# Re-planned step order, per-tile gather buffers and one fewer one-hot table in the DLRM tower kernel

A Trainium2 kernel in raw Bass, reviewed for correctness before it was run.

## The reference

~~~python
import numpy as np
import jax
import jax.numpy as jnp
def _softmax(x, axis=-1):
    return jax.nn.softmax(x, axis=axis)
def _gelu(x):
    return jax.nn.gelu(x, approximate=True)
def _silu(x):
    return jax.nn.silu(x)
def _sigmoid(x):
    return jax.nn.sigmoid(x)
def _layernorm(x, axis=-1, eps=1e-05):
    m = jnp.mean(x, axis=axis, keepdims=True)
    v = jnp.var(x, axis=axis, keepdims=True)
    return (x - m) / jnp.sqrt(v + eps)
def _scatter_add(tgt, idx, src, axis=0):
    return tgt.at[idx].add(src)
def _segment_sum(src, seg, n):
    return jax.ops.segment_sum(src, seg, n)
kernel_name = 'mk_dlrm_tower_d1_rec_r8_937e51'
def setup_inputs(seed: int=0):
    np.random.seed(seed)
    _w = jnp.asarray
    def _rec_inputs():
        import jax
        import jax.numpy as jnp
        _tk = jax.random.key(seed)
        ids = jnp.stack([jax.random.randint(jax.random.fold_in(_tk, 200 + f), (512,), 0, v, jnp.int32) for f, v in enumerate([1250, 1000, 1250, 125000, 12500, 1250, 1000, 1000, 12500, 12500, 1000, 1250, 12500, 1000, 12500, 1000, 1000, 1250, 12500, 12500, 1250, 1000, 1000, 12500, 1000, 1000])], axis=1)
        tbl_0 = 0.05 * jax.random.normal(jax.random.fold_in(_tk, 500 + 0), (1250, 128), jnp.float32)
        tbl_1 = 0.05 * jax.random.normal(jax.random.fold_in(_tk, 500 + 1), (1000, 128), jnp.float32)
        tbl_2 = 0.05 * jax.random.normal(jax.random.fold_in(_tk, 500 + 2), (1250, 128), jnp.float32)
        tbl_3 = 0.05 * jax.random.normal(jax.random.fold_in(_tk, 500 + 3), (125000, 128), jnp.float32)
        tbl_4 = 0.05 * jax.random.normal(jax.random.fold_in(_tk, 500 + 4), (12500, 128), jnp.float32)
        tbl_5 = 0.05 * jax.random.normal(jax.random.fold_in(_tk, 500 + 5), (1250, 128), jnp.float32)
        tbl_6 = 0.05 * jax.random.normal(jax.random.fold_in(_tk, 500 + 6), (1000, 128), jnp.float32)
        tbl_7 = 0.05 * jax.random.normal(jax.random.fold_in(_tk, 500 + 7), (1000, 128), jnp.float32)
        tbl_8 = 0.05 * jax.random.normal(jax.random.fold_in(_tk, 500 + 8), (12500, 128), jnp.float32)
        tbl_9 = 0.05 * jax.random.normal(jax.random.fold_in(_tk, 500 + 9), (12500, 128), jnp.float32)
        tbl_10 = 0.05 * jax.random.normal(jax.random.fold_in(_tk, 500 + 10), (1000, 128), jnp.float32)
        tbl_11 = 0.05 * jax.random.normal(jax.random.fold_in(_tk, 500 + 11), (1250, 128), jnp.float32)
        tbl_12 = 0.05 * jax.random.normal(jax.random.fold_in(_tk, 500 + 12), (12500, 128), jnp.float32)
        tbl_13 = 0.05 * jax.random.normal(jax.random.fold_in(_tk, 500 + 13), (1000, 128), jnp.float32)
        tbl_14 = 0.05 * jax.random.normal(jax.random.fold_in(_tk, 500 + 14), (12500, 128), jnp.float32)
        tbl_15 = 0.05 * jax.random.normal(jax.random.fold_in(_tk, 500 + 15), (1000, 128), jnp.float32)
        tbl_16 = 0.05 * jax.random.normal(jax.random.fold_in(_tk, 500 + 16), (1000, 128), jnp.float32)
        tbl_17 = 0.05 * jax.random.normal(jax.random.fold_in(_tk, 500 + 17), (1250, 128), jnp.float32)
        tbl_18 = 0.05 * jax.random.normal(jax.random.fold_in(_tk, 500 + 18), (12500, 128), jnp.float32)
        tbl_19 = 0.05 * jax.random.normal(jax.random.fold_in(_tk, 500 + 19), (12500, 128), jnp.float32)
        tbl_20 = 0.05 * jax.random.normal(jax.random.fold_in(_tk, 500 + 20), (1250, 128), jnp.float32)
        tbl_21 = 0.05 * jax.random.normal(jax.random.fold_in(_tk, 500 + 21), (1000, 128), jnp.float32)
        tbl_22 = 0.05 * jax.random.normal(jax.random.fold_in(_tk, 500 + 22), (1000, 128), jnp.float32)
        tbl_23 = 0.05 * jax.random.normal(jax.random.fold_in(_tk, 500 + 23), (12500, 128), jnp.float32)
        tbl_24 = 0.05 * jax.random.normal(jax.random.fold_in(_tk, 500 + 24), (1000, 128), jnp.float32)
        tbl_25 = 0.05 * jax.random.normal(jax.random.fold_in(_tk, 500 + 25), (1000, 128), jnp.float32)
        _rk = jax.random.fold_in(_tk, 7)
        r_dense_features = -0.000520686 + 1.00062 * jax.random.normal(jax.random.fold_in(_rk, 101), (512, 128), jnp.float32)
        W_top1 = 0.0405887 * jax.random.normal(jax.random.fold_in(_tk, 801), (607, 512), jnp.float32)
        W_top2 = 0.0441942 * jax.random.normal(jax.random.fold_in(_tk, 802), (512, 256), jnp.float32)
        W_top3 = 0.0625 * jax.random.normal(jax.random.fold_in(_tk, 803), (256, 1), jnp.float32)
        b_top1 = jnp.zeros((512,), jnp.float32)
        b_top2 = jnp.zeros((256,), jnp.float32)
        return (r_dense_features, ids, tbl_0, tbl_1, tbl_2, tbl_3, tbl_4, tbl_5, tbl_6, tbl_7, tbl_8, tbl_9, tbl_10, tbl_11, tbl_12, tbl_13, tbl_14, tbl_15, tbl_16, tbl_17, tbl_18, tbl_19, tbl_20, tbl_21, tbl_22, tbl_23, tbl_24, tbl_25, W_top1, b_top1, W_top2, b_top2, W_top3)
    r_dense_features, ids, tbl_0, tbl_1, tbl_2, tbl_3, tbl_4, tbl_5, tbl_6, tbl_7, tbl_8, tbl_9, tbl_10, tbl_11, tbl_12, tbl_13, tbl_14, tbl_15, tbl_16, tbl_17, tbl_18, tbl_19, tbl_20, tbl_21, tbl_22, tbl_23, tbl_24, tbl_25, W_top1, b_top1, W_top2, b_top2, W_top3 = _rec_inputs()
    def _L0_rec_setup():
        import jax, jax.numpy as jnp
        import numpy as np
        NUM_SPARSE = 26
        EMBED_DIM = 128
        BATCH = 2048
        key = jax.random.key(seed)
        k1, k2 = jax.random.split(key)
        dense_features = jax.random.normal(k1, (BATCH, EMBED_DIM), dtype=jnp.float32)
        sparse_features = jax.random.normal(k2, (BATCH, NUM_SPARSE, EMBED_DIM), dtype=jnp.float32)
        return {'dense_features': dense_features, 'sparse_features': sparse_features}
    _L0_rec_all = _L0_rec_setup()
    _L0_rec_in = {k: v for k, v in _L0_rec_all.items() if k in ()}
    del _L0_rec_all
    return {'r_dense_features': r_dense_features, 'ids': ids, 'tbl_0': tbl_0, 'tbl_1': tbl_1, 'tbl_2': tbl_2, 'tbl_3': tbl_3, 'tbl_4': tbl_4, 'tbl_5': tbl_5, 'tbl_6': tbl_6, 'tbl_7': tbl_7, 'tbl_8': tbl_8, 'tbl_9': tbl_9, 'tbl_10': tbl_10, 'tbl_11': tbl_11, 'tbl_12': tbl_12, 'tbl_13': tbl_13, 'tbl_14': tbl_14, 'tbl_15': tbl_15, 'tbl_16': tbl_16, 'tbl_17': tbl_17, 'tbl_18': tbl_18, 'tbl_19': tbl_19, 'tbl_20': tbl_20, 'tbl_21': tbl_21, 'tbl_22': tbl_22, 'tbl_23': tbl_23, 'tbl_24': tbl_24, 'tbl_25': tbl_25, 'W_top1': W_top1, 'b_top1': b_top1, 'W_top2': W_top2, 'b_top2': b_top2, 'W_top3': W_top3}
def reference(r_dense_features, ids, tbl_0, tbl_1, tbl_2, tbl_3, tbl_4, tbl_5, tbl_6, tbl_7, tbl_8, tbl_9, tbl_10, tbl_11, tbl_12, tbl_13, tbl_14, tbl_15, tbl_16, tbl_17, tbl_18, tbl_19, tbl_20, tbl_21, tbl_22, tbl_23, tbl_24, tbl_25, W_top1, b_top1, W_top2, b_top2, W_top3):
    import jax
    import jax.numpy as jnp
    def _L0_rec_ref(dense_features, sparse_features):
        import jax, jax.numpy as jnp
        import numpy as np
        NUM_SPARSE = 26
        EMBED_DIM = 128
        BATCH = 2048
        F = NUM_SPARSE + 1
        combined = jnp.concatenate([dense_features[:, None, :], sparse_features], axis=1)
        interactions = jnp.einsum('bfd,bgd->bfg', combined, combined)
        iu, ju = jnp.triu_indices(F, k=1)
        interactions_flat = interactions[:, iu, ju]
        return jnp.concatenate([dense_features, interactions_flat], axis=1)
    e = jnp.stack([tbl_0[ids[:, 0]], tbl_1[ids[:, 1]], tbl_2[ids[:, 2]], tbl_3[ids[:, 3]], tbl_4[ids[:, 4]], tbl_5[ids[:, 5]], tbl_6[ids[:, 6]], tbl_7[ids[:, 7]], tbl_8[ids[:, 8]], tbl_9[ids[:, 9]], tbl_10[ids[:, 10]], tbl_11[ids[:, 11]], tbl_12[ids[:, 12]], tbl_13[ids[:, 13]], tbl_14[ids[:, 14]], tbl_15[ids[:, 15]], tbl_16[ids[:, 16]], tbl_17[ids[:, 17]], tbl_18[ids[:, 18]], tbl_19[ids[:, 19]], tbl_20[ids[:, 20]], tbl_21[ids[:, 21]], tbl_22[ids[:, 22]], tbl_23[ids[:, 23]], tbl_24[ids[:, 24]], tbl_25[ids[:, 25]]], axis=1)
    z = _L0_rec_ref(r_dense_features, e)
    z = z.reshape(z.shape[0], -1)
    h = jnp.concatenate([z, r_dense_features], axis=1)
    h = jnp.maximum(h @ W_top1 + b_top1, 0.0)
    h = jnp.maximum(h @ W_top2 + b_top2, 0.0)
    y = h @ W_top3
    return y
_drawn_inputs = setup_inputs
def setup_inputs(seed=0):
    import zlib
    import numpy as np
    out = dict(_drawn_inputs(seed))
    spreads = {'b_top1': (0.0, 0.1), 'b_top2': (0.0, 0.1)}
    factors = {}
    for name, (base, spread) in spreads.items():
        noise = np.random.default_rng([zlib.crc32(name.encode()), seed]).standard_normal(out[name].shape)
        drawn = base * np.exp(spread * noise) if base else spread * noise
        out[name] = jnp.asarray(drawn.astype(out[name].dtype))
    for name, factor in factors.items():
        out[name] = (out[name] * factor).astype(out[name].dtype)
    return out
~~~

## The kernel before

This version passed the check below.

~~~python
from contextlib import ExitStack
import numpy as np
import concourse.bass as bass
from concourse import mybir
ALU = mybir.AluOpType
ACT = mybir.ActivationFunctionType
F32 = mybir.dt.float32
F32R = mybir.dt.float32r
I32 = mybir.dt.int32
U32 = mybir.dt.uint32
P = 128
BATCH, DIM, TABLES = 512, 128, 26
TILES = BATCH // P
FEATURES = TABLES + 1
H1, H2 = 512, 256
ROWS = [1250, 1000, 1250, 125000, 12500, 1250, 1000, 1000, 12500, 12500, 1000, 1250, 12500,
        1000, 12500, 1000, 1000, 1250, 12500, 12500, 1250, 1000, 1000, 12500, 1000, 1000]
ONEHOT = [1, 6, 7, 10, 13, 15, 16, 21, 22, 24, 25]
GATHERED = [t for t in range(TABLES) if t not in ONEHOT]
NOH, NG = len(ONEHOT), len(GATHERED)
CHUNKS = 8
PADDED_ROWS = P * CHUNKS
PARTS = 2
SLOT_FEATURE = [0] + [1 + t for t in ONEHOT] + [1 + t for t in GATHERED]
SLOTS = 32
REACH = FEATURES // 2
VECTORS = REACH + 1
QUADS = P // 4
UNITS = [(0, 8, 0), (8, 8, 1), (16, 8, 0), (24, 8, 1)]
REGION_BANKS = [2, 2]
BLOCKS = 4
CLASSES = -(-VECTORS // BLOCKS)
SCALAR_MOVES = (2, 3)
GROUP = 4
GROUPS = [list(range(g, min(g + GROUP, NG))) for g in range(0, NG, GROUP)]
RING = 4
GROUP_BEHIND = {1: 1, 3: 1, 4: 1, 6: 1, 7: 1, 9: 1, 10: 1}
LANDED_BEFORE_NEXT = (0, 1, 2, 3)
WARM_UP = 24
HALVES = 2
SPREAD_REGION = {"vector": 0, "scalar": 1}
SCALAR_CHUNKS = 1
FILL = 30
def class_vectors(k):
    return min(BLOCKS, VECTORS - BLOCKS * k)
def block_partitions(r):
    return 32 * sum(class_vectors(k) > r for k in range(CLASSES))
def plan_steps():
    groups = [("group", t, g) for t in range(TILES) for g in range(len(GROUPS))]
    def take(t, n):
        out = [x for x in groups[:n] if x[1] <= t]
        del groups[:len(out)]
        return out
    def front(i):
        return [("cast", i, 0)] if i < NOH else []
    def rest(i):
        return [("bcast", i), ("mark", i, 0), ("cast", i, 1), ("mark", i, 1)] if i < NOH else []
    steps = front(0) + rest(0) + front(1) + rest(1)
    for i in range(NOH):
        steps += front(i + 2) + [("onehot", i)] + rest(i + 2)
        if i == 0:
            steps.append(("dense",))
        steps += take(TILES, GROUP_BEHIND.get(i, 0))
    def grams(t):
        return take(t, len(GROUPS)) + [("gram", t, u) for u in range(len(UNITS))]
    def layers(t):
        return [("layer1", t, 0), ("layer1", t, 1), ("layer2", t)]
    steps += grams(0) + grams(1) + layers(0) + layers(1)
    steps += grams(2) + layers(2) + grams(3) + layers(3)
    return steps + [("turn",)]
STEPS = plan_steps()
def plan_ring():
    number, emptied_by = {}, {}
    for s in STEPS:
        if s[0] not in ("bcast", "cast", "mark", "gram"):
            number[s] = len(number)
            emptied_by[s] = "scalar"
            if s[0] == "layer2" or (s[0] == "layer1" and s[2] == 1) or (s[0] == "group" and s[1] > 1 and s[2] % 2):
                emptied_by[s] = "vector"
    return number, emptied_by
USE, EMPTIED_BY = plan_ring()
USES = sorted(USE, key=USE.get)
def emptied(engine, last_use):
    return sum(EMPTIED_BY[s] == engine for s in USES[:last_use + 1])
def build(nc, dense, ids_cols, ids_rows, tables, w_pairs, w_dense_a, w_dense_b, b1, w2, b2, w3, out):
    ctx = ExitStack()
    with ctx:
        def sb(name, shape, dt=F32):
            return ctx.enter_context(nc.sbuf_tensor(name, shape, dt))
        def sem(name):
            return ctx.enter_context(nc.semaphore(name))
        idx = sb("idx", [P, TILES * TABLES], I32)
        ids_in = sb("ids_in", [NOH, BATCH], I32)
        ids_r = sb("ids_r", [NOH, BATCH], F32R)
        pick = sb("pick", [NOH, NOH], F32R)
        row = sb("row", [P, CHUNKS])
        minus_row = sb("minus_row", [P, CHUNKS])
        ident = sb("ident", [P, P])
        dense_sb = sb("dense_sb", [P, TILES, DIM])
        gath = sb("gath", [P, 2, NG, DIM])
        xT = sb("xT", [P, TILES, QUADS, 4, SLOTS])
        table = sb("table", [P, 3, CHUNKS * DIM])
        parts = sb("parts", [P, 2, PARTS, CHUNKS * DIM], F32R)
        distance = sb("distance", [P, 2, BATCH])
        onehot = sb("onehot", [P, 2, CHUNKS, BATCH], F32R)
        overlaid = sb("overlaid", [P, REACH], I32)
        stage = sb("stage", [P, 2, 4, VECTORS, QUADS])
        pairs = sb("pairs", [P, 2, BLOCKS, P])
        wp = sb("wp", [P, BLOCKS, H1])
        wd = sb("wd", [P, 3, H1])
        denseT = sb("denseT", [P, BATCH])
        b1_sb = sb("b1_sb", [P, H1 // P])
        w2_sb = sb("w2_sb", [P, H1 // P, H2])
        b2_bc = sb("b2_bc", [P, H2])
        w3_bc = sb("w3_bc", [P, H2])
        h1T = sb("h1T", [P, 2, H1 // P, P])
        h2 = sb("h2", [P, H2])
        h2w = sb("h2w", [P, H2])
        y = sb("y", [P, TILES])
        y_rows = sb("y_rows", [TILES, P])
        bank = [ctx.enter_context(nc.psum_tensor(f"bank{i}", [P, 512], F32)) for i in range(RING)]
        gram = [ctx.enter_context(nc.psum_tensor(f"gram{i}", [P, 4 * banks, P], F32))
                for i, banks in enumerate(REGION_BANKS)]
        idx_loaded = sem("idx_loaded")
        ids_loaded = sem("ids_loaded")
        ids_rounded = sem("ids_rounded")
        pick_ready = sem("pick_ready")
        bcast_full = sem("bcast_full")
        table_loaded = [sem(f"table_loaded{i}") for i in range(NOH)]
        dense_loaded = sem("dense_loaded")
        wd_loaded = sem("wd_loaded")
        wp_loaded = sem("wp_loaded")
        b1_loaded = sem("b1_loaded")
        w2_loaded = sem("w2_loaded")
        b2_loaded = sem("b2_loaded")
        w3_loaded = sem("w3_loaded")
        rows_in = [[sem(f"rows_in{p}_{g}") for g in range(len(GROUPS))] for p in range(2)]
        ident_zeroed = sem("ident_zeroed")
        ident_ready = sem("ident_ready")
        row_ready = sem("row_ready")
        minus_row_ready = sem("minus_row_ready")
        pads_zeroed = sem("pads_zeroed")
        wd_summed = sem("wd_summed")
        distance_ready = sem("distance_ready")
        onehots_ready = {"scalar": sem("onehots_by_scalar"), "vector": sem("onehots_by_vector")}
        high_ready = sem("high_ready")
        parts_ready = sem("parts_ready")
        half_used = sem("half_used")
        bank_full = sem("bank_full")
        freed = {"scalar": sem("freed_by_scalar"), "vector": sem("freed_by_vector")}
        gram_full = sem("gram_full")
        base_copied = sem("base_copied")
        mask_filled = sem("mask_filled")
        mask_ready = sem("mask_ready")
        staged = sem("staged")
        moved = {"scalar": sem("moved_by_scalar"), "vector": sem("moved_by_vector")}
        denseT_copied = sem("denseT_copied")
        h2_biased = sem("h2_biased")
        y_ready = sem("y_ready")
        y_turned = sem("y_turned")
        y_stored = sem("y_stored")
        block = ctx.enter_context(nc.Block())
        @block.sync
        def _(sp):
            sp.dma_start(idx[:], ids_cols).then_inc(idx_loaded, 16)
            def load_table(i):
                if i >= 3:
                    sp.wait_ge(parts_ready, HALVES * (i - 2))
                sp.dma_start(table[:, i % 3, :], tables[ONEHOT[i]].rearrange("(p c) d -> p (c d)", c=CHUNKS)
                             ).then_inc(table_loaded[i], 16)
            load_table(0)
            load_table(1)
            sp.dma_start(dense_sb[:], dense).then_inc(dense_loaded, 16)
            load_table(2)
            sp.dma_start(wd[:, 0, :], w_dense_a).then_inc(wd_loaded, 16)
            sp.dma_start(wd[:, 1, :], w_dense_b).then_inc(wd_loaded, 16)
            for i in range(3, NOH):
                load_table(i)
            full = sum(block_partitions(r) == P for r in range(BLOCKS))
            last = block_partitions(BLOCKS - 1)
            sp.dma_start(wp[:, 0:full, :], w_pairs[:, 0:full, :]).then_inc(wp_loaded, 16)
            sp.dma_start(wp[0:last, full:BLOCKS, :], w_pairs[0:last, full:BLOCKS, :]).then_inc(wp_loaded, 16)
            sp.dma_start(b1_sb[:], b1).then_inc(b1_loaded, 16)
            sp.dma_start(w2_sb[:], w2).then_inc(w2_loaded, 16)
            sp.dma_start(b2_bc[:], b2.broadcast_to([P, H2])).then_inc(b2_loaded, 16)
            sp.dma_start(w3_bc[:], w3.broadcast_to([P, H2])).then_inc(w3_loaded, 16)
            sp.wait_ge(y_turned, 1)
            sp.dma_start(out.rearrange("(t p) o -> t (p o)", t=TILES), y_rows[:]).then_inc(y_stored, 16)
            sp.wait_ge(y_stored, 16)
        @block.gpsimd
        def _(pool):
            nc.gpsimd.memset(ident[:], 0.0).then_inc(ident_zeroed, 1)
            pool.wait_ge(ident_zeroed, 1)
            nc.gpsimd.affine_select(out=ident[:], in_=ident[:], compare_op=ALU.not_equal, fill=1.0, base=0,
                                    pattern=[[-1, P]], channel_multiplier=1).then_inc(ident_ready, 1)
            nc.gpsimd.iota(row[:], [[1, CHUNKS]], base=0, channel_multiplier=CHUNKS,
                           allow_small_or_imprecise_dtypes=True).then_inc(row_ready, 1)
            nc.gpsimd.iota(minus_row[:], [[-1, CHUNKS]], base=0, channel_multiplier=-CHUNKS,
                           allow_small_or_imprecise_dtypes=True).then_inc(minus_row_ready, 1)
            mask = overlaid[0:32, :]
            nc.gpsimd.memset(mask, 1).then_inc(mask_filled, 1)
            pool.wait_ge(mask_filled, 1)
            nc.gpsimd.affine_select(out=mask, in_=mask, compare_op=ALU.is_gt, fill=0.0, base=0,
                                    pattern=[[-1, REACH]], channel_multiplier=1).then_inc(mask_filled, 1)
            pool.wait_ge(mask_filled, 2)
            nc.gpsimd.affine_select(out=mask, in_=mask, compare_op=ALU.is_ge, fill=0.0, base=REACH,
                                    pattern=[[1, REACH]], channel_multiplier=-1).then_inc(mask_filled, 1)
            pool.wait_ge(idx_loaded, 16)
            for t in range(TILES):
                for g, group in enumerate(GROUPS):
                    if t >= 2:
                        pool.wait_ge(bank_full, USE[("group", t - 2, g)] + 1)
                    for s in group:
                        nc.gpsimd.indirect_dma_start(
                            gath[:, t % 2, s, :], None, tables[GATHERED[s]],
                            bass.IndirectOffsetOnAxis(
                                idx[:, t * TABLES + GATHERED[s]:t * TABLES + GATHERED[s] + 1].bitcast(U32), 0),
                        ).then_inc(rows_in[t % 2][g], 16)
                    if g in LANDED_BEFORE_NEXT:
                        pool.wait_ge(rows_in[t % 2][g], 16 * len(group) * (t // 2 + 1))
        def unit_columns(s, first, n):
            _, t, u = s
            first_quad, quads, region = UNITS[u]
            return (stage[:, t % 2, :, 0:n, first_quad:first_quad + quads],
                    gram[region][:, 0:quads, 0:4 * FEATURES].rearrange("p q (j c) -> p j c q", j=4)[:, :, first:first + n, :])
        def bcast_bank(i, engine):
            n = BATCH // P
            return gram[SPREAD_REGION[engine]][:, i % 2 * n:i % 2 * n + n, :].rearrange("p a b -> p (a b)")
        def half_chunks(half):
            n = CHUNKS // HALVES
            chunks = list(range(half * n, half * n + n))
            return chunks[:n - SCALAR_CHUNKS], chunks[n - SCALAR_CHUNKS:]
        def half_columns(half):
            n = CHUNKS * DIM // HALVES
            return slice(half * n, half * n + n)
        def moves(t, classes):
            for k in classes:
                for j in range(4):
                    n = class_vectors(k)
                    yield (pairs[32 * k:32 * k + 32, t % 2, 0:n, QUADS * j:QUADS * j + QUADS],
                           stage[32 * j:32 * j + 32, t % 2, j, BLOCKS * k:BLOCKS * k + n, :])
        def feature_bank(s):
            src = bank[USE[s] % RING]
            if s[0] == "dense":
                return (xT[:, :, :, :, 0].rearrange("p t q j -> p t j q"),
                        src[:].rearrange("p (t j q) -> p t j q", t=TILES, j=4))
            if s[0] == "onehot":
                return (xT[:, :, :, :, 1 + s[1]].rearrange("p t q j -> p t j q"),
                        src[:].rearrange("p (t j q) -> p t j q", t=TILES, j=4))
            _, t, g = s
            s0, n = 1 + NOH + GROUPS[g][0], len(GROUPS[g])
            return (xT[:, t, :, :, s0:s0 + n].rearrange("p q j s -> p s j q"),
                    src[:, 0:n * P].rearrange("p (s j q) -> p s j q", s=n, j=4))
        def hidden(s):
            _, t, half = s
            for n in range(H1 // P // HALVES):
                c = half * (H1 // P // HALVES) + n
                yield h1T[:, t % 2, c, :], bank[USE[s] % RING][:, n * P:(n + 1) * P], b1_sb[:, c:c + 1]
        @block.scalar
        def _(act):
            act.dma_start(ids_in[:], ids_rows).then_inc(ids_loaded, 16)
            act.wait_ge(ident_ready, 1)
            nc.scalar.copy(pick[:], ident[0:NOH, 0:NOH]).then_inc(pick_ready, 1)
            act.wait_ge(ids_loaded, 16)
            nc.scalar.copy(ids_r[:], ids_in[:]).then_inc(ids_rounded, 1)
            act.wait_ge(minus_row_ready, 1)
            for s in STEPS:
                if s in USE and EMPTIED_BY[s] == "scalar":
                    act.wait_ge(bank_full, USE[s] + 1)
                if s[0] == "cast":
                    _, i, half = s
                    act.wait_ge(table_loaded[i], 16)
                    if i >= 2:
                        if half == 0:
                            act.wait_ge(half_used, i - 1)
                        else:
                            act.wait_ge(bank_full, USE[("onehot", i - 2)] + 1)
                    c = half_columns(half)
                    nc.scalar.copy(parts[:, i % 2, 0, c], table[:, i % 3, c]).then_inc(high_ready, 1)
                elif s[0] == "mark":
                    _, i, half = s
                    if half == 0:
                        act.wait_ge(bcast_full, i + 1)
                    for k, c in enumerate(half_chunks(half)[1]):
                        n = (HALVES * i + half) * SCALAR_CHUNKS + k
                        if n >= 2:
                            act.wait_ge(onehots_ready["scalar"], n - 1)
                        nc.scalar.activation(distance[:, n % 2, :], bcast_bank(i, "scalar"), ACT.Abs,
                                             bias=minus_row[:, c:c + 1]).then_inc(distance_ready, 1)
                        act.wait_ge(distance_ready, n + 1)
                        nc.scalar.activation(onehot[:, i % 2, c, :], distance[:, n % 2, :], ACT.Relu, bias=1.0,
                                             scale=-1.0).then_inc(onehots_ready["scalar"], 1)
                elif s[0] == "gram":
                    n = len(UNITS) * s[1] + s[2]
                    act.wait_ge(gram_full, n + 1)
                    t, u = s[1:]
                    if t >= 2 and u == 0:
                        act.wait_ge(moved["vector"], t - 1)
                    dst, src = unit_columns(s, REACH, VECTORS)
                    nc.scalar.copy(dst, src).then_inc(base_copied, 1)
                    if u == len(UNITS) - 1:
                        if t >= 2:
                            act.wait_ge(bank_full, USE[("layer1", t - 2, 1)] + 1)
                        act.wait_ge(staged, n + 1)
                        for dst, src in moves(t, SCALAR_MOVES):
                            last = nc.scalar.copy(dst, src)
                        last.then_inc(moved["scalar"], 1)
                elif s[0] == "layer1" and EMPTIED_BY[s] == "scalar":
                    if s == ("layer1", 0, 0):
                        act.wait_ge(b1_loaded, 16)
                    if s[1] >= 2:
                        act.wait_ge(bank_full, USE[("layer2", s[1] - 2)] + 1)
                    for dst, src, bias in hidden(s):
                        last = nc.scalar.activation(dst, src, ACT.Relu, bias=bias)
                    last.then_inc(freed["scalar"], 1)
                elif s[0] == "turn":
                    nc.scalar.copy(y_rows[:], bank[USE[s] % RING][0:TILES, 0:P]).then_inc(y_turned, 1)
                elif s in USE and EMPTIED_BY[s] == "scalar":
                    if s[0] == "dense":
                        nc.scalar.copy(denseT[:], bank[USE[s] % RING][:]).then_inc(denseT_copied, 1)
                    dst, src = feature_bank(s)
                    nc.scalar.copy(dst, src).then_inc(freed["scalar"], 1)
        @block.vector
        def _(dve):
            nc.vector.memset(xT[:, :, :, :, FEATURES:SLOTS], 0.0).then_inc(pads_zeroed, 1)
            dve.wait_ge(row_ready, 1)
            dve.wait_ge(mask_filled, 3)
            for j in range(1, 4):
                nc.vector.tensor_copy(overlaid[32 * j:32 * j + 32, :], overlaid[0:32, :]).then_inc(mask_ready, 1)
            for s in STEPS:
                if s in USE and EMPTIED_BY[s] == "vector":
                    dve.wait_ge(bank_full, USE[s] + 1)
                if s[0] == "cast":
                    _, i, half = s
                    dve.wait_ge(high_ready, HALVES * i + half + 1)
                    c = half_columns(half)
                    nc.vector.tensor_tensor(parts[:, i % 2, 1, c], table[:, i % 3, c],
                                            parts[:, i % 2, 0, c].bitcast(F32), ALU.subtract).then_inc(parts_ready, 1)
                elif s[0] == "mark":
                    _, i, half = s
                    if half == 0:
                        dve.wait_ge(bcast_full, i + 1)
                    for c in half_chunks(half)[0]:
                        last = nc.vector.tensor_scalar(onehot[:, i % 2, c, :], bcast_bank(i, "vector"),
                                                       row[:, c:c + 1], None, ALU.is_equal)
                    last.then_inc(onehots_ready["vector"], 1)
                elif s[0] == "gram":
                    n = len(UNITS) * s[1] + s[2]
                    if n == 0:
                        dve.wait_ge(mask_ready, 3)
                    t, u = s[1:]
                    dve.wait_ge(base_copied, n + 1)
                    dst, src = unit_columns(s, 0, REACH)
                    mask = overlaid[:].unsqueeze(1).unsqueeze(3).broadcast_to([P, 4, REACH, UNITS[u][1]])
                    nc.vector.copy_predicated(dst, mask, src).then_inc(staged, 1)
                    if u == len(UNITS) - 1:
                        if t >= 2:
                            dve.wait_ge(bank_full, USE[("layer1", t - 2, 1)] + 1)
                        dve.wait_ge(staged, n + 1)
                        for dst, src in moves(t, [k for k in range(CLASSES) if k not in SCALAR_MOVES]):
                            last = nc.vector.tensor_copy(dst, src)
                        last.then_inc(moved["vector"], 1)
                elif s[0] == "layer1" and EMPTIED_BY[s] == "vector":
                    if s == ("layer1", 0, 1):
                        dve.wait_ge(b1_loaded, 16)
                    if s[1] >= 2:
                        dve.wait_ge(bank_full, USE[("layer2", s[1] - 2)] + 1)
                    for dst, src, bias in hidden(s):
                        last = nc.vector.tensor_scalar(dst, src, bias, 0.0, ALU.add, ALU.max)
                    last.then_inc(freed["vector"], 1)
                elif s[0] == "layer2":
                    t = s[1]
                    if t == 0:
                        dve.wait_ge(b2_loaded, 16)
                        dve.wait_ge(w3_loaded, 16)
                    else:
                        dve.wait_ge(y_ready, t)
                    nc.vector.tensor_tensor(h2[:], bank[USE[s] % RING][:, 0:H2], b2_bc[:], ALU.add
                                            ).then_inc(freed["vector"], 1)
                    dve.wait_ge(freed["vector"], emptied("vector", USE[s]))
                    nc.vector.scalar_tensor_tensor(out=h2w[:], in0=h2[:], scalar=0.0, in1=w3_bc[:], op0=ALU.max,
                                                   op1=ALU.mult, accum_out=y[:, t:t + 1]).then_inc(y_ready, 1)
                elif s in USE and EMPTIED_BY[s] == "vector":
                    dst, src = feature_bank(s)
                    nc.vector.tensor_copy(dst, src).then_inc(freed["vector"], 1)
                if s == ("dense",):
                    dve.wait_ge(wd_loaded, 32)
                    nc.vector.tensor_tensor(wd[:, 2, :], wd[:, 0, :], wd[:, 1, :], ALU.add).then_inc(wd_summed, 1)
        @block.tensor
        def _(pe):
            def wait_emptied(last_use):
                for engine in freed:
                    if emptied(engine, last_use):
                        pe.wait_ge(freed[engine], emptied(engine, last_use))
            pe.wait_ge(ident_ready, 1)
            for _ in range(WARM_UP):
                nc.tensor.transpose(bank[0][:, 0:P], ident[:], ident[:])
            for s in STEPS:
                if s in USE:
                    dst = bank[USE[s] % RING]
                    if USE[s] >= RING:
                        wait_emptied(USE[s] - RING)
                if s[0] == "bcast":
                    i = s[1]
                    if i == 0:
                        pe.wait_ge(pick_ready, 1)
                        pe.wait_ge(ids_rounded, 1)
                    for engine in SPREAD_REGION:
                        last = nc.tensor.matmul(bcast_bank(i, engine), pick[:, i:i + 1].broadcast_to([NOH, P]),
                                                ids_r[:], start=True, stop=True)
                    last.then_inc(bcast_full, 1)
                if s[0] == "dense":
                    pe.wait_ge(dense_loaded, 16)
                    for t in range(TILES):
                        last = nc.tensor.transpose(dst[:, t * P:(t + 1) * P], dense_sb[:, t, :], ident[:])
                    last.then_inc(bank_full, 1)
                elif s[0] == "onehot":
                    i = s[1]
                    for c in range(CHUNKS):
                        if c % (CHUNKS // HALVES) == 0:
                            half = HALVES * i + c // (CHUNKS // HALVES)
                            pe.wait_ge(onehots_ready["scalar"], SCALAR_CHUNKS * (half + 1))
                            pe.wait_ge(onehots_ready["vector"], half + 1)
                            pe.wait_ge(parts_ready, half + 1)
                        for part in range(PARTS):
                            last = nc.tensor.matmul(dst[:], parts[:, i % 2, part, c * DIM:(c + 1) * DIM],
                                                    onehot[:, i % 2, c, :],
                                                    start=(c == 0 and part == 0),
                                                    stop=(c == CHUNKS - 1 and part == PARTS - 1))
                        if c == CHUNKS // HALVES - 1:
                            last.then_inc(half_used, 1)
                    last.then_inc(bank_full, 1)
                elif s[0] == "group":
                    _, t, g = s
                    pe.wait_ge(rows_in[t % 2][g], 16 * len(GROUPS[g]) * (t // 2 + 1))
                    for n, slot in enumerate(GROUPS[g]):
                        last = nc.tensor.transpose(dst[:, n * P:(n + 1) * P], gath[:, t % 2, slot, :], ident[:])
                    last.then_inc(bank_full, 1)
                elif s[0] == "gram":
                    _, t, u = s
                    n = len(UNITS) * t + u
                    if n == 0:
                        pe.wait_ge(pads_zeroed, 1)
                    if u == 0:
                        wait_emptied(max(USE[x] for x in USE if x[0] in ("dense", "onehot") or
                                         (x[0] == "group" and x[1] == t)))
                    first_quad, quads, region = UNITS[u]
                    earlier = [m for m in range(n) if UNITS[m % len(UNITS)][2] == region]
                    if earlier:
                        pe.wait_ge(staged, earlier[-1] + 1)
                    for q in range(quads):
                        quad = xT[:, t, first_quad + q, :, :]
                        last = nc.tensor.matmul(gram[region][:, q, 0:4 * FEATURES], quad, quad[:, :, 0:FEATURES],
                                                start=True, stop=True)
                    last.then_inc(gram_full, 1)
                elif s[0] == "layer1":
                    _, t, half = s
                    if t == 0:
                        pe.wait_ge(wd_summed, 1)
                        pe.wait_ge(denseT_copied, 1)
                        pe.wait_ge(wp_loaded, 32)
                    if (t, half) == (TILES - 1, 0):
                        for _ in range(FILL):
                            nc.tensor.transpose(dst[:, 0:P], ident[:], ident[:])
                    for engine in moved:
                        pe.wait_ge(moved[engine], t + 1)
                    for n in range(H1 // P // HALVES):
                        h = slice((half * (H1 // P // HALVES) + n) * P, (half * (H1 // P // HALVES) + n + 1) * P)
                        to = dst[:, n * P:(n + 1) * P]
                        nc.tensor.matmul(to, wd[:, 2, h], denseT[:, t * P:(t + 1) * P], start=True, stop=False)
                        for r in range(BLOCKS):
                            k = block_partitions(r)
                            last = nc.tensor.matmul(to, wp[0:k, r, h], pairs[0:k, t % 2, r, :],
                                                    start=False, stop=(r == BLOCKS - 1))
                    last.then_inc(bank_full, 1)
                elif s[0] == "layer2":
                    t = s[1]
                    if t == 0:
                        pe.wait_ge(w2_loaded, 16)
                    for c in range(H1 // P):
                        if c % (H1 // P // HALVES) == 0:
                            half = ("layer1", t, c // (H1 // P // HALVES))
                            pe.wait_ge(freed[EMPTIED_BY[half]], emptied(EMPTIED_BY[half], USE[half]))
                        last = nc.tensor.matmul(dst[:, 0:H2], h1T[:, t % 2, c, :], w2_sb[:, c, :],
                                                start=(c == 0), stop=(c == H1 // P - 1))
                    last.then_inc(bank_full, 1)
                elif s[0] == "turn":
                    pe.wait_ge(y_ready, TILES)
                    nc.tensor.matmul(dst[0:TILES, 0:P], y[:], ident[:], start=True, stop=True).then_inc(bank_full, 1)
def pair_rows():
    first = np.cumsum([0] + [FEATURES - 1 - f for f in range(FEATURES - 1)])
    rows = np.full((P, BLOCKS), -1)
    for m in range(VECTORS):
        for slot in range(FEATURES):
            column = m if m < slot <= m + REACH and m < REACH else m + REACH
            if (slot - column) % FEATURES in range(1, REACH + 1):
                lo, hi = sorted((SLOT_FEATURE[slot], SLOT_FEATURE[column]))
                rows[32 * (m // BLOCKS) + slot, m % BLOCKS] = DIM + first[lo] + hi - lo - 1
    assert sorted(rows[rows >= 0]) == list(range(DIM, DIM + FEATURES * REACH))
    return rows
def kernel(**inputs):
    import concourse.bacc as bacc
    from concourse.bass_utils import run_bass_kernel_spmd
    w1 = np.asarray(inputs["W_top1"])
    ids = np.asarray(inputs["ids"])
    rows = pair_rows()
    w_pairs = np.zeros((P, BLOCKS, H1), w1.dtype)
    w_pairs[rows >= 0] = w1[rows[rows >= 0]]
    arrays = {
        "dense": np.asarray(inputs["r_dense_features"]).reshape(TILES, P, DIM).transpose(1, 0, 2),
        "ids_cols": ids.reshape(TILES, P, TABLES).transpose(1, 0, 2).reshape(P, TILES * TABLES),
        "ids_rows": ids.T[ONEHOT],
        **{f"tbl_{t}": np.asarray(inputs[f"tbl_{t}"]) for t in GATHERED},
        **{f"tbl_{t}": np.pad(np.asarray(inputs[f"tbl_{t}"]), ((0, PADDED_ROWS - ROWS[t]), (0, 0))) for t in ONEHOT},
        "w_pairs": w_pairs,
        "w_dense_a": w1[:DIM],
        "w_dense_b": w1[-DIM:],
        "b1": np.asarray(inputs["b_top1"]).reshape(H1 // P, P).T,
        "w2": np.asarray(inputs["W_top2"]).reshape(H1 // P, P, H2).transpose(1, 0, 2),
        "b2": np.asarray(inputs["b_top2"]).reshape(1, H2),
        "w3": np.asarray(inputs["W_top3"]).reshape(1, H2),
    }
    arrays = {f"in_{k}": np.ascontiguousarray(v) for k, v in arrays.items()}
    nc = bacc.Bacc("TRN2", target_bir_lowering=False, num_devices=1)
    aps = {k[3:]: nc.dram_tensor(k, v.shape, mybir.dt.from_np(v.dtype), kind="ExternalInput").ap()
           for k, v in arrays.items()}
    out = nc.dram_tensor("out", (BATCH, 1), F32, kind="ExternalOutput").ap()
    build(nc, aps["dense"], aps["ids_cols"], aps["ids_rows"], [aps[f"tbl_{t}"] for t in range(TABLES)],
          aps["w_pairs"], aps["w_dense_a"], aps["w_dense_b"], aps["b1"], aps["w2"], aps["b2"], aps["w3"], out)
    return run_bass_kernel_spmd(nc, [arrays], core_ids=[0]).results[0]["out"]
~~~

## The change

The change moves table 25 from the one-hot matmul path to the gather path. It gives each batch tile its own gather buffer and semaphores, so GpSimd no longer waits for transposes before refilling a slot. Start-up rounding of `pick` and `ids_r` moves from ScalarE to VectorE, with the pad memset split around it. The gather groups and layers of the later tiles are interleaved, and the warm-up and filler transposes are shortened and moved, so that TensorE stays busy.

~~~diff
--- before.py
+++ after.py
@@ -14,9 +14,9 @@
 FEATURES = TABLES + 1
 H1, H2 = 512, 256
 ROWS = [1250, 1000, 1250, 125000, 12500, 1250, 1000, 1000, 12500, 12500, 1000, 1250, 12500,
         1000, 12500, 1000, 1000, 1250, 12500, 12500, 1250, 1000, 1000, 12500, 1000, 1000]
-ONEHOT = [1, 6, 7, 10, 13, 15, 16, 21, 22, 24, 25]
+ONEHOT = [1, 6, 7, 10, 13, 15, 16, 21, 22, 24]
 GATHERED = [t for t in range(TABLES) if t not in ONEHOT]
 NOH, NG = len(ONEHOT), len(GATHERED)
 CHUNKS = 8
 PADDED_ROWS = P * CHUNKS
@@ -33,15 +33,15 @@
 SCALAR_MOVES = (2, 3)
 GROUP = 4
 GROUPS = [list(range(g, min(g + GROUP, NG))) for g in range(0, NG, GROUP)]
 RING = 4
-GROUP_BEHIND = {1: 1, 3: 1, 4: 1, 6: 1, 7: 1, 9: 1, 10: 1}
-LANDED_BEFORE_NEXT = (0, 1, 2, 3)
-WARM_UP = 24
+GROUP_BEHIND = {1: 1, 2: 1, 3: 1, 4: 1, 6: 1, 7: 1, 8: 1, 9: 1}
+LANDED_BEFORE_NEXT = 3
+WARM_UP = 9
 HALVES = 2
 SPREAD_REGION = {"vector": 0, "scalar": 1}
 SCALAR_CHUNKS = 1
-FILL = 30
+FILL = 10
 def class_vectors(k):
     return min(BLOCKS, VECTORS - BLOCKS * k)
 def block_partitions(r):
     return 32 * sum(class_vectors(k) > r for k in range(CLASSES))
@@ -54,20 +54,23 @@
     def front(i):
         return [("cast", i, 0)] if i < NOH else []
     def rest(i):
         return [("bcast", i), ("mark", i, 0), ("cast", i, 1), ("mark", i, 1)] if i < NOH else []
-    steps = front(0) + rest(0) + front(1) + rest(1)
+    steps = [("bcast", 0), ("mark", 0, 0), ("cast", 0, 0), ("mark", 0, 1), ("cast", 0, 1)]
+    steps += front(1) + rest(1)
     for i in range(NOH):
         steps += front(i + 2) + [("onehot", i)] + rest(i + 2)
         if i == 0:
             steps.append(("dense",))
         steps += take(TILES, GROUP_BEHIND.get(i, 0))
     def grams(t):
-        return take(t, len(GROUPS)) + [("gram", t, u) for u in range(len(UNITS))]
-    def layers(t):
-        return [("layer1", t, 0), ("layer1", t, 1), ("layer2", t)]
-    steps += grams(0) + grams(1) + layers(0) + layers(1)
-    steps += grams(2) + layers(2) + grams(3) + layers(3)
+        return [("gram", t, u) for u in range(len(UNITS))]
+    def layer1(t):
+        return [("layer1", t, 0), ("layer1", t, 1)]
+    steps += take(1, 2 * len(GROUPS)) + grams(0) + grams(1)
+    steps += layer1(0) + take(2, 4) + [("layer2", 0)] + grams(2)
+    steps += take(3, 2) + layer1(1) + take(3, 1) + [("layer2", 1)] + take(3, 1) + grams(3)
+    steps += layer1(2) + [("layer1", 3, 0), ("layer2", 2), ("layer1", 3, 1), ("layer2", 3)]
     return steps + [("turn",)]
 STEPS = plan_steps()
 def plan_ring():
     number, emptied_by = {}, {}
@@ -96,9 +99,9 @@
         row = sb("row", [P, CHUNKS])
         minus_row = sb("minus_row", [P, CHUNKS])
         ident = sb("ident", [P, P])
         dense_sb = sb("dense_sb", [P, TILES, DIM])
-        gath = sb("gath", [P, 2, NG, DIM])
+        gath = sb("gath", [P, TILES, NG, DIM])
         xT = sb("xT", [P, TILES, QUADS, 4, SLOTS])
         table = sb("table", [P, 3, CHUNKS * DIM])
         parts = sb("parts", [P, 2, PARTS, CHUNKS * DIM], F32R)
         distance = sb("distance", [P, 2, BATCH])
@@ -133,9 +136,9 @@
         b1_loaded = sem("b1_loaded")
         w2_loaded = sem("w2_loaded")
         b2_loaded = sem("b2_loaded")
         w3_loaded = sem("w3_loaded")
-        rows_in = [[sem(f"rows_in{p}_{g}") for g in range(len(GROUPS))] for p in range(2)]
+        rows_in = [[sem(f"rows_in{p}_{g}") for g in range(len(GROUPS))] for p in range(TILES)]
         ident_zeroed = sem("ident_zeroed")
         ident_ready = sem("ident_ready")
         row_ready = sem("row_ready")
         minus_row_ready = sem("minus_row_ready")
@@ -207,18 +210,15 @@
                                     pattern=[[1, REACH]], channel_multiplier=-1).then_inc(mask_filled, 1)
             pool.wait_ge(idx_loaded, 16)
             for t in range(TILES):
                 for g, group in enumerate(GROUPS):
-                    if t >= 2:
-                        pool.wait_ge(bank_full, USE[("group", t - 2, g)] + 1)
                     for s in group:
                         nc.gpsimd.indirect_dma_start(
-                            gath[:, t % 2, s, :], None, tables[GATHERED[s]],
+                            gath[:, t, s, :], None, tables[GATHERED[s]],
                             bass.IndirectOffsetOnAxis(
                                 idx[:, t * TABLES + GATHERED[s]:t * TABLES + GATHERED[s] + 1].bitcast(U32), 0),
-                        ).then_inc(rows_in[t % 2][g], 16)
-                    if g in LANDED_BEFORE_NEXT:
-                        pool.wait_ge(rows_in[t % 2][g], 16 * len(group) * (t // 2 + 1))
+                        ).then_inc(rows_in[t][g], 16)
+                    pool.wait_ge(rows_in[t][g], 16 * LANDED_BEFORE_NEXT)
         def unit_columns(s, first, n):
             _, t, u = s
             first_quad, quads, region = UNITS[u]
             return (stage[:, t % 2, :, 0:n, first_quad:first_quad + quads],
@@ -258,12 +258,8 @@
                 yield h1T[:, t % 2, c, :], bank[USE[s] % RING][:, n * P:(n + 1) * P], b1_sb[:, c:c + 1]
         @block.scalar
         def _(act):
             act.dma_start(ids_in[:], ids_rows).then_inc(ids_loaded, 16)
-            act.wait_ge(ident_ready, 1)
-            nc.scalar.copy(pick[:], ident[0:NOH, 0:NOH]).then_inc(pick_ready, 1)
-            act.wait_ge(ids_loaded, 16)
-            nc.scalar.copy(ids_r[:], ids_in[:]).then_inc(ids_rounded, 1)
             act.wait_ge(minus_row_ready, 1)
             for s in STEPS:
                 if s in USE and EMPTIED_BY[s] == "scalar":
                     act.wait_ge(bank_full, USE[s] + 1)
@@ -321,9 +317,14 @@
                     dst, src = feature_bank(s)
                     nc.scalar.copy(dst, src).then_inc(freed["scalar"], 1)
         @block.vector
         def _(dve):
-            nc.vector.memset(xT[:, :, :, :, FEATURES:SLOTS], 0.0).then_inc(pads_zeroed, 1)
+            dve.wait_ge(ident_ready, 1)
+            nc.vector.tensor_copy(pick[:], ident[0:NOH, 0:NOH]).then_inc(pick_ready, 1)
+            nc.vector.memset(xT[:, 0, :, :, FEATURES:SLOTS], 0.0).then_inc(pads_zeroed, 1)
+            dve.wait_ge(ids_loaded, 16)
+            nc.vector.tensor_copy(ids_r[:], ids_in[:]).then_inc(ids_rounded, 1)
+            nc.vector.memset(xT[:, 1:TILES, :, :, FEATURES:SLOTS], 0.0).then_inc(pads_zeroed, 1)
             dve.wait_ge(row_ready, 1)
             dve.wait_ge(mask_filled, 3)
             for j in range(1, 4):
                 nc.vector.tensor_copy(overlaid[32 * j:32 * j + 32, :], overlaid[0:32, :]).then_inc(mask_ready, 1)
@@ -408,8 +409,11 @@
                     for engine in SPREAD_REGION:
                         last = nc.tensor.matmul(bcast_bank(i, engine), pick[:, i:i + 1].broadcast_to([NOH, P]),
                                                 ids_r[:], start=True, stop=True)
                     last.then_inc(bcast_full, 1)
+                    if i == 0:
+                        for _ in range(FILL):
+                            nc.tensor.transpose(bank[0][:, 0:P], ident[:], ident[:])
                 if s[0] == "dense":
                     pe.wait_ge(dense_loaded, 16)
                     for t in range(TILES):
                         last = nc.tensor.transpose(dst[:, t * P:(t + 1) * P], dense_sb[:, t, :], ident[:])
@@ -431,17 +435,17 @@
                             last.then_inc(half_used, 1)
                     last.then_inc(bank_full, 1)
                 elif s[0] == "group":
                     _, t, g = s
-                    pe.wait_ge(rows_in[t % 2][g], 16 * len(GROUPS[g]) * (t // 2 + 1))
+                    pe.wait_ge(rows_in[t][g], 16 * len(GROUPS[g]))
                     for n, slot in enumerate(GROUPS[g]):
-                        last = nc.tensor.transpose(dst[:, n * P:(n + 1) * P], gath[:, t % 2, slot, :], ident[:])
+                        last = nc.tensor.transpose(dst[:, n * P:(n + 1) * P], gath[:, t, slot, :], ident[:])
                     last.then_inc(bank_full, 1)
                 elif s[0] == "gram":
                     _, t, u = s
                     n = len(UNITS) * t + u
                     if n == 0:
-                        pe.wait_ge(pads_zeroed, 1)
+                        pe.wait_ge(pads_zeroed, 2)
                     if u == 0:
                         wait_emptied(max(USE[x] for x in USE if x[0] in ("dense", "onehot") or
                                          (x[0] == "group" and x[1] == t)))
                     first_quad, quads, region = UNITS[u]
@@ -458,11 +462,8 @@
                     if t == 0:
                         pe.wait_ge(wd_summed, 1)
                         pe.wait_ge(denseT_copied, 1)
                         pe.wait_ge(wp_loaded, 32)
-                    if (t, half) == (TILES - 1, 0):
-                        for _ in range(FILL):
-                            nc.tensor.transpose(dst[:, 0:P], ident[:], ident[:])
                     for engine in moved:
                         pe.wait_ge(moved[engine], t + 1)
                     for n in range(H1 // P // HALVES):
                         h = slice((half * (H1 // P // HALVES) + n) * P, (half * (H1 // P // HALVES) + n + 1) * P)
~~~

## The check

The check is the build for the chip, then a run in the instruction-level simulator with its race detector on. The run must end, and the outputs must be finite and agree with the reference within bounds. The ways it can end:

A. it passes
B. a data race: two accesses to the same memory (SBUF, PSUM or DRAM) that nothing orders, a PSUM bank conflict among them
C. a semaphore race: a wait that different increments can meet, or an increment or clear that is not ordered with a wait and can change what the wait sees
D. deadlock or hang: instructions wait on each other for ever, whether the build finds the cycle, the simulator stops, or the run times out
E. NaN or inf turns up in an output or on the way
F. wrong values: finite, but they differ from the reference by more than the check allows
G. a read of memory that was never written or still holds another tile's data, or an access out of bounds
H. the build refuses the kernel: no space, an operand or instruction that the hardware rules do not allow, or a check of the builder such as low-precision accumulation
I. the chip stops the program with an error

## The review, before the run

**Step plan.** `NOH` is 10, `NG` is 16, and there are four groups of four per tile. `GROUP_BEHIND` takes eight groups, which are all of tiles 0 and 1. `take(1, 2 * len(GROUPS))` then returns nothing. `take(2, 4)` takes tile 2, and `take(3, 2)`, `take(3, 1)`, `take(3, 1)` take tile 3. All 16 groups are placed before their grams. Ring uses run 0 to 39 with `turn` last.

**Deadlock.** ScalarE, VectorE and TensorE walk the same `STEPS`, and their waits on one another name the same or an earlier step, except that ScalarE at `("cast", i + 2, 0)` waits for the first half of `("onehot", i)`, the next step, which does not need that cast. PE at `("layer1", 1, 0)` (use 28) waits for use 24 to be emptied. `gram(3,3)` waits for `layer1(1,1)` (use 29), which PE has already issued. The start-up chain ident → `pick` and `ids_r` on VectorE → `bcast` 0 → marks has no cycle.

**Reused buffers.**
- `pairs` is guarded by `bank_full` of `layer1(t-2,1)`.
- `h1T` is guarded by `layer2(t-2)`, uses 25 and 31. Both precede `layer1` of tiles 2 and 3.
- `stage` is guarded by `moved["vector"]`, by `gram_full`, which PE raises for tile t after its wait for `moved["scalar"]` at `layer1` of tile t-2, and, for VectorE's writes, by ScalarE order through `base_copied`.
- `gath` is written once per tile, so dropping the reuse wait is sound.

**PSUM.** The filler transposes write `bank[0]` before `("onehot", 0)`, its first user, and nothing reads them. `bcast` i+2 follows `onehot` i, which waits for both engines' marks. Gram regions wait on `staged`.

**Pads and start-up.** There are two `pads_zeroed` increments and PE waits for 2. `pick_ready` and `ids_rounded` still guard the first broadcast.

**Slots and numerics.** 1 + 10 + 16 = 27 slots. `pair_rows` derives the weights from `SLOT_FEATURE`. Table 25 is now gathered in fp32, which cannot lose accuracy.

**Gather throttle.** `pool.wait_ge(rows_in[t][g], 16 * LANDED_BEFORE_NEXT)` waits for 48 while four DMAs will bring 64. Any three completions could meet it. No data depends on this wait, because PE waits for the full 64. A strict race detector could still object, since the old code always waited for a full group.

**SBUF space: the least trusted place.** `gath = sb("gath", [P, TILES, NG, DIM])` grows from 2·15·512 = 15,360 to 4·16·512 = 32,768 bytes per partition. Every tensor stays allocated in one `ExitStack`, so the total per partition is:
- `xT` 65,536; `gath` 32,768; `onehot` 32,768; `parts` 16,384; `stage` 14,336; `table` 12,288. Subtotal 174,080.
- `wp` 8,192; `wd` 6,144; `distance`, `pairs`, `w2_sb` and `h1T` 4,096 each. Running total 204,800.
- `ids_in`, `ids_r`, `dense_sb` and `denseT` 2,048 each. Running total 212,992.
- `b2_bc`, `w3_bc`, `h2` and `h2w` 1,024 each. Running total 217,088.
- `ident` and `y_rows` 512 each, `idx` 416, small ones 188. Total 218,716.

The `[NOH, BATCH]` tensors cost their row bytes on all 128 partitions, so they save nothing. The Trainium skill's page on SBUF gives 224 KiB active per partition on trn2. It leaves about 208 KiB, or 212,992 bytes, after the 16 KiB descriptor scratch for software-generated DMAs. This kernel issues such DMAs through `indirect_dma_start`, and the `Bacc` call passes nothing to shrink the scratch.

The old total was about 201,300 bytes and fitted. The new one is over by about 5,700 bytes, before any padding or constants. The space is exhausted among the last small tensors, from the first 1,024-byte one (`b2_bc`) on. No line frees or overlays anything to compensate.

If the reservation were not enforced, 218,716 would fit in 229,376. The 48-of-64 wait would then be the remaining doubt.

Chances: A 0.21, B 0.03, C 0.15, D 0.02, E 0.01, F 0.02, G 0.01, H 0.54, I 0.01.

Forecast: H

## The result

The version was refused by the build.

~~~text
AssertionError: ran out of SBUF while allocating tensor h1T (dt.float32[128, 2, 4, 128]); need 4096B, have 736B (base=228608, top=229344)
  line 529, in kernel: build(nc, aps["dense"], aps["ids_cols"], aps["ids_rows"], [aps[f"tbl_{t}"] for t in range(TABLES)],
  line 119, in build: h1T = sb("h1T", [P, 2, H1 // P, P])
  line 92, in sb: return ctx.enter_context(nc.sbuf_tensor(name, shape, dt))
~~~

## The repair

A later version passed the same check. Against the failing version:

~~~diff
--- before.py
+++ after.py
@@ -35,12 +35,12 @@
 GROUPS = [list(range(g, min(g + GROUP, NG))) for g in range(0, NG, GROUP)]
 RING = 4
 GROUP_BEHIND = {1: 1, 2: 1, 3: 1, 4: 1, 6: 1, 7: 1, 8: 1, 9: 1}
-LANDED_BEFORE_NEXT = 3
 WARM_UP = 9
 HALVES = 2
 SPREAD_REGION = {"vector": 0, "scalar": 1}
 SCALAR_CHUNKS = 1
 FILL = 10
+GATHER_TILES = 3
 def class_vectors(k):
     return min(BLOCKS, VECTORS - BLOCKS * k)
 def block_partitions(r):
@@ -100,7 +100,7 @@
         minus_row = sb("minus_row", [P, CHUNKS])
         ident = sb("ident", [P, P])
         dense_sb = sb("dense_sb", [P, TILES, DIM])
-        gath = sb("gath", [P, TILES, NG, DIM])
+        gath = sb("gath", [P, GATHER_TILES, NG, DIM])
         xT = sb("xT", [P, TILES, QUADS, 4, SLOTS])
         table = sb("table", [P, 3, CHUNKS * DIM])
         parts = sb("parts", [P, 2, PARTS, CHUNKS * DIM], F32R)
@@ -138,6 +138,7 @@
         b2_loaded = sem("b2_loaded")
         w3_loaded = sem("w3_loaded")
         rows_in = [[sem(f"rows_in{p}_{g}") for g in range(len(GROUPS))] for p in range(TILES)]
+        last_row_in = [[sem(f"last_row_in{p}_{g}") for g in range(len(GROUPS))] for p in range(TILES)]
         ident_zeroed = sem("ident_zeroed")
         ident_ready = sem("ident_ready")
         row_ready = sem("row_ready")
@@ -211,13 +212,16 @@
             pool.wait_ge(idx_loaded, 16)
             for t in range(TILES):
                 for g, group in enumerate(GROUPS):
+                    if t >= GATHER_TILES:
+                        pool.wait_ge(bank_full, USE[("group", t - GATHER_TILES, g)] + 1)
                     for s in group:
+                        landed = last_row_in if s == group[-1] else rows_in
                         nc.gpsimd.indirect_dma_start(
-                            gath[:, t, s, :], None, tables[GATHERED[s]],
+                            gath[:, t % GATHER_TILES, s, :], None, tables[GATHERED[s]],
                             bass.IndirectOffsetOnAxis(
                                 idx[:, t * TABLES + GATHERED[s]:t * TABLES + GATHERED[s] + 1].bitcast(U32), 0),
-                        ).then_inc(rows_in[t][g], 16)
-                    pool.wait_ge(rows_in[t][g], 16 * LANDED_BEFORE_NEXT)
+                        ).then_inc(landed[t][g], 16)
+                    pool.wait_ge(rows_in[t][g], 16 * (len(group) - 1))
         def unit_columns(s, first, n):
             _, t, u = s
             first_quad, quads, region = UNITS[u]
@@ -436,9 +440,10 @@
                     last.then_inc(bank_full, 1)
                 elif s[0] == "group":
                     _, t, g = s
-                    pe.wait_ge(rows_in[t][g], 16 * len(GROUPS[g]))
+                    pe.wait_ge(rows_in[t][g], 16 * (len(GROUPS[g]) - 1))
+                    pe.wait_ge(last_row_in[t][g], 16)
                     for n, slot in enumerate(GROUPS[g]):
-                        last = nc.tensor.transpose(dst[:, n * P:(n + 1) * P], gath[:, t, slot, :], ident[:])
+                        last = nc.tensor.transpose(dst[:, n * P:(n + 1) * P], gath[:, t % GATHER_TILES, slot, :], ident[:])
                     last.then_inc(bank_full, 1)
                 elif s[0] == "gram":
                     _, t, u = s
~~~

## Which parts matter

Each of these was run through the same check:

- only the part of the repair at lines 44 to 44 (from `def class_vectors(k):`) of the failing version: was refused by the build, as before
- only the part of the repair at lines 141 to 141 (from `ident_zeroed = sem("ident_zeroed")`) of the failing version: was refused by the build, as before
- the repair without its part at lines 38 to 38 (from `LANDED_BEFORE_NEXT = 3`) of the failing version: passed the check
- the repair without its part at lines 103 to 103 (from `gath = sb("gath", [P, TILES, NG, DIM])`) of the failing version: was refused by the build, as before
- the repair without its part at lines 439 to 441 (from `pe.wait_ge(rows_in[t][g], 16 * len(GROUPS[g]))`) of the failing version: was refused by the build ("IndexError: index 3 for dimension 1 is out of range [0, 3) for [128, 3, 16, 128]. Note bass does not support negative indexing. /   line 533, in kernel: build(nc, aps["dense"], aps["ids_cols"], aps["ids_rows"], [aps[f"tbl_{t}"] for t in range(TABLES)], /   line 394, in build: @block.tensor")

## Why

The fault is SBUF space, and one line causes it: `gath = sb("gath", [P, TILES, NG, DIM])`. Before the change `gath` held 2 tiles of 15 gathered tables, which is 2·15·512 = 15,360 bytes per partition. It now holds 4 tiles of 16, which is 32,768 bytes. Two causes add up: a slot for every tile, and a sixteenth gathered table once 25 left `ONEHOT`. Nothing else shrinks to match. The `[NOH, BATCH]` tensors lose a row, but not bytes per partition.

Every tensor is entered into one `ExitStack`, so all are live together and are placed in declaration order. From `idx` to `w3_bc` they come to 212,044 bytes. Rounding `pick`, `overlaid` and `b1_sb` up to 32 bytes makes 212,096.

The message gives `base=228608` when `h1T` is reached. The difference is 16,512 bytes, or 16 KiB plus 128. That fits the 16 KiB descriptor scratch that the Trainium skill's page on SBUF subtracts from 224 KiB, plus 128 bytes that the message does not name. The top, 229,344, is 224 KiB less 32 bytes. So 736 bytes remain and `h1T` needs 2·4·128·4 = 4,096.

`h1T` is only the first tensor that does not fit. With `h2`, `h2w`, `y` and `y_rows` the whole demand is 218,784 bytes against 229,344 − 16,512 = 212,832. The kernel is 5,952 bytes over. The earlier version needed about 201,376 on the same count.

The repair shrinks `gath` to `[P, GATHER_TILES, NG, DIM]` with three tiles, or 24,576 bytes. The demand falls to 210,592 and about 2,240 bytes stay free. This cures the fault: the space is really given back. Three is the most tiles that fit beside the other tensors as declared, since `gath` may take at most 26,816 bytes.

The part runs agree. The repair without the `gath` line was refused by the build. Without the change at lines 439 to 441, the build got past allocation and stopped in the tensor block, because index 3 is out of range for `[128, 3, 16, 128]`. The reader must therefore use `t % GATHER_TILES`, and the gather's destination must do so too. The `GATHER_TILES` constant alone and the `last_row_in` semaphores alone left the refusal as it was. Dropping `LANDED_BEFORE_NEXT` is only tidying; the repair passed with that line left in.

With three slots, tile 3 gathers over tile 0's rows. The repair adds `pool.wait_ge(bank_full, USE[("group", t - GATHER_TILES, g)] + 1)`, so that PE's transposes of tile 0's group come first. By the code this is the only thing that orders the refill after those reads; the repair without it is not run.

The `last_row_in` split has nothing to do with space. The failing version waited for `16 * LANDED_BEFORE_NEXT`, or 48, on a semaphore that four DMAs raise to 64. The repair gives the fourth DMA its own semaphore, so the wait counts exactly the other three. Whether the old 48-of-64 wait would have failed the check is not settled: the build stopped first, and no run has the smaller `gath` with that wait.

## On a chip

No program is built, so nothing reaches a chip, but the limit is not only the checker's. With the reserved 16,512 bytes the tensors need 235,296 bytes per partition, and the Trainium skill's page on SBUF gives 224 KiB (229,376) active on trn2. They would fit only by giving up part of the descriptor scratch, which the same page ties to software-generated DMAs, the kind this kernel issues from GpSimd.

## The review in hindsight

The review forecast the right letter and the right cause. The deciding step was to recompute `gath` ("grows from 2·15·512 = 15,360 to 4·16·512 = 32,768 bytes"), add every tensor per partition, and hold the sum against 212,992 after the scratch rather than against the full 224 KiB. It also checked that the old total fitted, which ties the overflow to the change.

One real flaw: it said space runs out "from the first 1,024-byte one (`b2_bc`) on". That running total was sorted by size. In declaration order `b2_bc` and `w3_bc` come before `h1T` and are placed; `h1T` is the first to fail.

Its excess of about 5,700 bytes left out rounding to 32 bytes and the small extra reservations, which make it 5,952. The doubt about the 48-of-64 wait was ranked second; the runs neither confirm nor refute it, though the repair removes that wait's ambiguity.

## What to carry to other kernels

When a change gives a buffer more slots, recompute the bytes per partition of all tensors that are live together, and compare with the usable space after the reserved scratch. A tensor with few partitions still costs its full row bytes, so a smaller first dimension saves nothing. To name the tensor that fails, add in declaration order with the allocator's rounding. If slots are then taken back, the writer's index and the reader's index have to change together: the repair without its reader change stopped with an index error. Check too that each refill of a shared slot waits for the earlier reads of it, as the repair's added `bank_full` wait does.
